# A change to a kernel

A Trainium2 kernel in raw Bass for eight cores. Each change is traced through the code before it is run; then its result is given, and at the end why.

## The inputs

The reference program's inputs, by name, type and shape, before any split over the cores:

~~~text
L0_attn_x: float32 [8, 2048, 2048]
L0_attn_w_project: float32 [6144, 2048]
L0_attn_w_out: float32 [2048, 2048]
L0_ffn_base_w: float32 [2048, 2048]
L0_ffn_base_b: float32 [2048]
L0_ffn_router_w: float32 [8, 2048]
L0_ffn_router_b: float32 [8]
L0_ffn_lora_A: float32 [8, 2048, 16]
L0_ffn_lora_B: float32 [8, 16, 2048]
L1_attn_rms_w: float32 [2048]
L1_attn_A_w: float32 [2048, 2048]
L1_attn_A_b: float32 [2048]
L1_attn_B_w: float32 [2048, 2048]
L1_attn_Ca_w: float32 [2048, 2048]
L1_attn_Cb_w: float32 [2048, 2048]
L1_attn_D_w: float32 [2048, 2048]
L1_attn_out_w: float32 [2048, 2048]
L1_attn_out_b: float32 [2048]
L1_ffn_gate_up_packed: int32 [11264, 256]
L1_ffn_gate_up_scales: float16 [16, 11264]
L1_ffn_down_packed: int32 [2048, 704]
L1_ffn_down_scales: float16 [44, 2048]
~~~

## The kernel

This version passes the check below. Parts that the changes do not touch are left out, as marked.

~~~python
import numpy as np
import ml_dtypes
import concourse.bass as bass
import concourse.mybir as mybir
from concourse.bass_utils import run_bass_kernel_spmd
F32 = mybir.dt.float32
BF16 = mybir.dt.bfloat16
# ... lines 8 to 13 stand in the diff
B = 8
D = 2048
T = 2048
TH = 1024
NCH = 16
NH = 16
HD = 128
EE = 8
ER = 128
IH = 5632
GUO = 11264
# ... lines 25 to 30 stand in the diff
_q = np.arange(IH)
SIGH = 4 * (_q % 1408) + _q // 1408
def _tile_chunks(wT):
# ... lines 34 to 37 left out
def stage_shared(inputs):
    g = {}
    sd, sh = SIGD, SIGH
    wq = np.ascontiguousarray(inputs["L0_attn_w_project"]).T[sd]
    t = np.empty((NH, NCH, 128, 384), np.float32)
    for h in range(NH):
# ... lines 44 to 63 left out
    rowp = np.concatenate([sh, IH + sh])
# ... lines 65 to 67 left out
    g["gusc"] = np.ascontiguousarray(np.repeat(gsc, 32, axis=0).reshape(4, 128, GUO))
    dn16 = np.ascontiguousarray(np.asarray(inputs["L1_ffn_down_packed"])[sd].view(np.int16).T)
    g["dn16"] = np.ascontiguousarray(dn16.reshape(11, 128, D))
# ... lines 71 to 77 stand in the diff
        self.sems = {}
        self.cnt = {}
        self.guards = {}
        self._semctx = []
        self.dma_sems = set()
        base = (nc.sbuf_base + 31) // 32 * 32
        self.freelist = [(base, nc.sbuf_top)]
        self.live = {}
        self.hwm = 0
    def sem(self, name):
        if name not in self.sems:
            g = self.nc.semaphore(name)
            h = g.__enter__()
            self._semctx.append(g)
            self.sems[name] = h
            self.cnt[name] = 0
        return self.sems[name]
    def inc(self, instr, name, k=1):
        instr.then_inc(self.sem(name), k)
        self.cnt[name] += k
        if k >= 16 and k % 16 == 0:
            self.dma_sems.add(name)
        return self.cnt[name]
    def n(self, name):
        self.sem(name)
        return self.cnt[name]
    def w(self, eng, name, val):
        if val > 0:
            eng.wait_ge(self.sem(name), val)
    def dinc(self, instr, name, idx, k=16):
        self.inc(instr, f"{name}_{idx % 2}", k)
    def dw(self, eng, name, idx, k=16):
        eng.wait_ge(self.sem(f"{name}_{idx % 2}"), k * (idx // 2 + 1))
    def dwfull(self, eng, name, total0, total1):
        self.w(eng, f"{name}_0", total0)
        self.w(eng, f"{name}_1", total1)
    def vop(self, instr, name="vch"):
        return self.inc(instr, name, 1)
    def vwait(self, eng, name="vch"):
        self.w(eng, name, self.n(name))
    def sb(self, name, shape, dt):
# ... lines 119 to 121 left out
        nb *= _DTSIZE[dt]
# ... lines 123 to 150 left out
class DQ:
    def __init__(self, kb, ins, scr):
        self.kb = kb
# ... lines 154 to 169 stand in the diff
            return (self.ins["gu16"][wb, :, sl * 512:(sl + 1) * 512],
# ... lines 171 to 177 stand in the diff
            while self.st_i < self.nu and (self.st_i <= self.ld_i - lag or self.ld_i >= self.nu):
                self._store(eng)
# ... lines 180 to 188 stand in the diff
                break
# ... lines 190 to 247 stand in the diff
    for qq in range(4):
        kts = list(range(4 * qq + 4))
        for i in range(0, len(kts), 2):
# ... lines 251 to 257 left out
ATT_GROUPS = _att_sched()
ATT_NG = len(ATT_GROUPS)
# ... lines 260 to 264 left out
for _gi, (_qq, _) in enumerate(ATT_GROUPS):
# ... lines 266 to 268 left out
def build_program(upto=99):
    nc = bass.Bass("TRN2", target_bir_lowering=False)
    ins = {}
    ins["xT"] = nc.dram_tensor("xT", [D, T], F32, kind="ExternalInput").ap()
    ins["wqkv"] = nc.dram_tensor("wqkv", [NH, NCH, 128, 384], F32, kind="ExternalInput").ap()
    for nm in ["woT", "baseT", "OwT", "AwT", "BwT", "CawT", "CbwT", "DwT"]:
        ins[nm] = nc.dram_tensor(nm, [NCH, NCH, 128, 128], F32, kind="ExternalInput").ap()
    for nm, shape in [("base_b", [128, NCH]), ("A_b", [128, NCH]), ("out_b", [128, NCH]),
                      ("rms_w", [128, NCH]), ("routerT", [128, NCH * EE]),
                      ("router_b", [EE, 1]), ("aallT", [128, NCH * ER]), ("ballT", [ER, D])]:
        ins[nm] = nc.dram_tensor(nm, shape, F32, kind="ExternalInput").ap()
    ins["gu16"] = nc.dram_tensor("gu16", [4, 128, GUO], I16, kind="ExternalInput").ap()
    ins["gusc"] = nc.dram_tensor("gusc", [4, 128, GUO], F16, kind="ExternalInput").ap()
    ins["dn16"] = nc.dram_tensor("dn16", [11, 128, D], I16, kind="ExternalInput").ap()
    ins["dnsc"] = nc.dram_tensor("dnsc", [11, 128, D], F16, kind="ExternalInput").ap()
# ... lines 284 to 302 left out
    kb = KB(nc)
    sb, free = kb.sb, kb.free
# ... lines 305 to 324 left out
    dq = DQ(kb, ins, scr)
    blockg = nc.Block()
    block = blockg.__enter__()
    @block.gpsimd
    def _(g):
        for tile, val in [(ONESF, 1.0), (ONESB, 1.0), (CEXPS, RSQ_HD),
                          (CEXPB, EXP_BIAS), (CN2K, 1.0 / D)]:
            kb.inc(g.memset(tile[:], val), "inim", 1)
        for dst, src in [(BBH[:], ins["base_b"]), (OBH[:], ins["out_b"]),
                         (ABH[:], ins["A_b"]), (RWH[:], ins["rms_w"]),
                         (RBH[:], ins["router_b"]), (BAL[:], ins["ballT"]),
                         (AAL[:], ins["aallT"]), (RTW[:], ins["routerT"])]:
            kb.inc(g.dma_start(out=dst, in_=src), "ini", 16)
        kb.inc(g.dma_start(out=IDENT[:].bitcast(U16), in_=c_ident.ap()), "ini", 16)
        kb.inc(g.dma_start(out=IDENTF[:], in_=c_identf.ap()), "ini", 16)
        kb.inc(g.dma_start(out=TRIM[:].bitcast(U16), in_=c_tri.ap()), "ini", 16)
        kb.inc(g.dma_start(out=EMAP[:].bitcast(U16), in_=c_emap.ap()), "ini", 16)
# ... lines 342 to 347 left out
    SQT = sb("SQT", [128, TH], F32)
    TR0 = sb("TR0", [128, TH], F32)
    p_big = kb.ps("p_big", [128, 2048], F32)
    p_m1 = kb.ps("p_m1", [128, 512], F32)
    p_m2 = kb.ps("p_m2", [128, 512], F32)
# ... lines 353 to 358 left out
    def _(sync):
        for hc in range(32):
            kb.w(sync, "f0", 2 * (hc - 1))
            kb.dinc(sync.dma_start(out=XB[hc % 2][:], in_=xsrc(hc)), "xl0", hc)
        dq.pump_sync(sync, 2, lag=99)
    @block.scalar
    def _(s):
        for hc in range(32):
            kb.dw(s, "xl0", hc)
            kb.w(s, "f0", 2 * hc)
            kb.inc(s.activation(SQT[:], XB[hc % 2][:], AF.Square), "sq0", 1)
    @block.vector
    def _(v):
        for hc in range(32):
            th = hc % 2
            kb.dw(v, "xl0", hc)
            v.wait_ge(kb.sem("sq0"), hc + 1)
            if hc < 2:
                i1 = v.tensor_copy(S1A[:, th * TH:(th + 1) * TH], XB[hc % 2][:])
                i2 = v.tensor_copy(S2A[:, th * TH:(th + 1) * TH], SQT[:])
            else:
                i1 = v.tensor_add(S1A[:, th * TH:(th + 1) * TH], S1A[:, th * TH:(th + 1) * TH], XB[hc % 2][:])
                i2 = v.tensor_add(S2A[:, th * TH:(th + 1) * TH], S2A[:, th * TH:(th + 1) * TH], SQT[:])
            kb.inc(i1, "f0", 1)
            kb.inc(i2, "f0", 1)
    @block.tensor
    def _(t):
        t.wait_ge(kb.sem("ini"), INI)
        t.wait_ge(kb.sem("inim"), INIM)
        t.wait_ge(kb.sem("f0"), 64)
        for s4 in range(4):
            i = t.matmul(p_big[:, s4 * 512:(s4 + 1) * 512], ONESF[:],
                         S1A[:, s4 * 512:(s4 + 1) * 512], start=True, stop=True)
        kb.inc(i, "c0t", 1)
        t.wait_ge(kb.sem("c0s"), 1)
        for s4 in range(4):
            i = t.matmul(p_big[:, s4 * 512:(s4 + 1) * 512], ONESF[:],
                         S2A[:, s4 * 512:(s4 + 1) * 512], start=True, stop=True)
        kb.inc(i, "c0t", 1)
    @block.scalar
    def _(s):
        s.wait_ge(kb.sem("c0t"), 1)
        kb.inc(s.activation(M1R[:], p_big[:], AF.Identity, scale=CN2K[:, 0:1]), "c0s", 1)
        s.wait_ge(kb.sem("c0t"), 2)
        kb.inc(s.activation(S2A[:], p_big[:], AF.Identity, scale=CN2K[:, 0:1]), "c0s", 1)
        s.wait_ge(kb.sem("c0v"), 1)
        kb.inc(s.activation(RSTD[:], S1A[:], AF.Sqrt), "c0s", 1)
    @block.vector
    def _(v):
        v.wait_ge(kb.sem("c0s"), 2)
        kb.vop(v.tensor_tensor(S1A[:], M1R[:], M1R[:], AL.mult))
        kb.vwait(v)
        kb.vop(v.tensor_tensor(S2A[:], S2A[:], S1A[:], AL.subtract))
        kb.vwait(v)
        kb.vop(v.tensor_scalar(S2A[:], S2A[:], 1e-5, None, AL.add, AL.bypass))
        kb.vwait(v)
        kb.inc(v.reciprocal(S1A[:], S2A[:]), "c0v", 1)
    @block.sync
    def _(sync):
        for hc in range(32):
            if hc < 2:
                sync.wait_ge(kb.sem("f0"), 64)
                sync.wait_ge(kb.sem("sq0"), 32)
            else:
                kb.w(sync, "a0", hc - 1)
            kb.dinc(sync.dma_start(out=XB[hc % 2][:], in_=xsrc(hc)), "xl0b", hc)
        dq.pump_sync(sync, 4)
    @block.vector
    def _(v):
        v.wait_ge(kb.sem("c0s"), 3)
        for hc in range(32):
            c, th = hc // 2, hc % 2
            kb.dw(v, "xl0b", hc)
            kb.w(v, "a0", hc)
            kb.vop(v.tensor_tensor(TR0[:], XB[hc % 2][:], M1R[:, th * TH:(th + 1) * TH], AL.subtract))
            kb.vwait(v)
            i = v.tensor_tensor(XN0[:, c * T + th * TH:c * T + (th + 1) * TH], TR0[:],
                                RSTD[:, th * TH:(th + 1) * TH], AL.mult)
            kb.inc(i, "a0", 1)
        dq.vec(v, 4)
    free("S1A", "S2A", "SQT", "TR0", "M1R", "RSTD", "XB0", "XB1")
    if upto >= 1:
        OA = sb("OA", [128, NH * T], BF16)
        QT = [sb(f"QT{i}", [128, T], BF16) for i in range(2)]
        KT = [sb(f"KT{i}", [128, T], BF16) for i in range(2)]
        VTF = [sb(f"VTF{i}", [128, T], BF16) for i in range(2)]
        EB = [sb(f"EB{i}", [128, 1024], BF16) for i in range(2)]
        RD = sb("RD", [128, 512], F32)
        @block.gpsimd
        def _(g):
            for h in range(NH):
                kb.w(g, "wqc", h - 1)
                for half in range(2):
# ... lines 452 to 460 stand in the diff
            t.wait_ge(kb.sem("inim"), INIM)
            def qkv_piece(hh, j):
                pi, s4 = j // 4, j % 4
                q = hh * 12 + j
                if j == 0:
                    kb.dw(t, "wq", hh, 32)
# ... lines 467 to 480 left out
            for h in range(NH):
# ... lines 482 to 492 left out
                base_grp = h * ATT_NG
                base_oan = h * 4
                def s_group(gi):
# ... lines 496 to 501 left out
                    for kti, (kt, qs, dg) in enumerate(rec):
                        i = t.matmul(p_big[:, half + kti * 512 + qs: half + (kti + 1) * 512],
# ... lines 504 to 534 left out
        def _(s):
            s.wait_ge(kb.sem("ini"), INI)
            s.wait_ge(kb.sem("inim"), INIM)
            def piece_evac(hh, j):
                q = hh * 12 + j
                pi, s4 = j // 4, j % 4
                dst = [QT, KT, VTF][pi][hh % 2]
# ... lines 542 to 576 left out
        def _(v):
            for h in range(NH):
# ... lines 579 to 582 left out
                for gi, (qq, rec) in enumerate(ATT_GROUPS):
                    if ATT_NMASK[gi]:
                        v.wait_ge(kb.sem("exf"), base_exp + ATT_CUMEXP[gi])
                        for kti, (kt, qs, dg) in enumerate(rec):
                            if dg is None:
                                continue
                            sl = EB[gi % 2][:, kti * 512 + 128 * dg:kti * 512 + 128 * dg + 128]
                            kb.inc(v.tensor_tensor(sl, sl, TRIM[:], AL.mult), "msk", 1)
                    if ATT_QLAST[qq] == gi:
                        v.wait_ge(kb.sem("oco"), base_grp + gi + 1)
                        kb.w(v, "oan", base_oan + qq)
                        kb.vop(v.reciprocal(RD[:], p_m2[:]))
                        kb.vwait(v)
# ... lines 596 to 601 left out
        def _(sync):
            dq.pump_sync(sync, 78)
        OAN_ALL = 4 * NH
    if upto >= 2:
# ... lines 606 to 614 left out
        LGD = sb("LGD", [128, 128], F32)
# ... lines 616 to 622 left out
        def _(g):
            for oc in range(NCH):
                if oc < 2:
                    g.wait_ge(kb.sem("oco"), NH * ATT_NG)
                else:
                    kb.w(g, "ept", 2 * (oc - 1))
                for hf in range(2):
                    kb.inc(g.dma_start(
                        out=WPA[oc % 2][:].rearrange("p (c o) -> p c o", o=128)[:, hf * 8:(hf + 1) * 8],
                        in_=ins["baseT"][oc, hf * 8:(hf + 1) * 8].transpose([1, 0, 2])), f"wp2_{oc % 2}", 16)
                    kb.inc(g.dma_start(
                        out=WPB[oc % 2][:].rearrange("p (c o) -> p c o", o=128)[:, hf * 8:(hf + 1) * 8],
                        in_=ins["woT"][oc, hf * 8:(hf + 1) * 8].transpose([1, 0, 2])), f"wp2_{oc % 2}", 16)
        @block.tensor
        def _(t):
            t.wait_ge(kb.sem("exf"), NH * ATT_TOTEXP)
# ... lines 639 to 651 left out
            t.wait_ge(kb.sem("vtk"), 2 * NH)
# ... lines 653 to 662 left out
            for s4 in range(4):
                i = t.matmul(p_big[:, s4 * 512:(s4 + 1) * 512], EMAP[0:EE, :],
# ... lines 665 to 667 left out
            for c in range(NCH):
                for s4 in range(4):
                    i = t.matmul(p_big[:, s4 * 512:(s4 + 1) * 512], AAL[:, c * ER:(c + 1) * ER],
# ... lines 671 to 674 left out
            for oc in range(NCH):
                kb.dw(t, "wp2", oc, 64)
                for th in range(2):
# ... lines 678 to 681 left out
                    for c in range(NCH):
                        for s2 in range(2):
                            t.matmul(p_big[:, half + s2 * 512:half + (s2 + 1) * 512],
# ... lines 685 to 687 left out
                    for c in range(NCH):
                        for s2 in range(2):
                            t.matmul(p_big[:, half + s2 * 512:half + (s2 + 1) * 512],
# ... lines 691 to 693 left out
                    for s2 in range(2):
                        i = t.matmul(p_big[:, half + s2 * 512:half + (s2 + 1) * 512],
# ... lines 696 to 700 left out
        def _(s):
            s.wait_ge(kb.sem("c2t"), 1)
            kb.inc(s.activation(LG8[0:EE, :], p_big[0:EE, :], AF.Identity, bias=RBH[0:EE, 0:1]), "c2s", 1)
            s.wait_ge(kb.sem("c2v0"), 1)
            for tc in range(NCH):
                i = s.activation(EL8[:, tc * 8:(tc + 1) * 8], LGD[:, tc * 8:(tc + 1) * 8],
                                 AF.Exp, bias=NM1A[:, tc:tc + 1], scale=1.0)
            kb.inc(i, "c2s", 1)
        @block.sync
        def _(sync):
# ... lines 711 to 716 stand in the diff
        @block.scalar
        def _(s):
            for hc in range(32):
                c, th = hc // 2, hc % 2
                s.wait_ge(kb.sem("epv"), hc + 1)
                kb.dinc(s.dma_start(out=scr["x1"].ap()[c * 128:(c + 1) * 128, th * TH:(th + 1) * TH],
                                   in_=X1B[hc % 2][:]), "x1s", hc)
        @block.vector
        def _(v):
            v.wait_ge(kb.sem("c2t"), 2)
            kb.vop(v.tensor_copy(LGD[:], p_m1[:, 0:128]))
            for tc in range(NCH):
                sl = LGD[:, tc * 8:(tc + 1) * 8]
                kb.vwait(v)
                kb.vop(v.reduce_max(COLS[:, 0:1], sl, axis=AX.X))
                kb.vwait(v)
                i = v.tensor_scalar(NM1A[:, tc:tc + 1], COLS[:, 0:1], -1.0, None, AL.mult, AL.bypass)
                kb.vop(i)
            kb.vwait(v)
            kb.inc(v.tensor_copy(MRK[:, 0:1], CN2K[:, 0:1]), "c2v0", 1)
            v.wait_ge(kb.sem("c2s"), 2)
            for half in range(2):
                for j in range(8):
                    tc = half * 8 + j
                    sl = LGD[:, tc * 8:(tc + 1) * 8]
                    kb.vwait(v)
                    kb.vop(v.reduce_max(COLS[:, 0:1], sl, axis=AX.X))
                    kb.vwait(v)
                    kb.vop(v.tensor_single_scalar(TMP8[:], sl, COLS[:, 0:1], AL.is_equal))
                    kb.vwait(v)
                    kb.vop(v.scalar_tensor_tensor(TMP8[:], TMP8[:], -1e9, sl, AL.mult, AL.add))
                    kb.vwait(v)
                    kb.vop(v.reduce_max(COLS[:, 1:2], TMP8[:], axis=AX.X))
                    kb.vwait(v)
                    kb.vop(v.tensor_single_scalar(TMP8[:], sl, COLS[:, 1:2], AL.is_ge))
                    kb.vwait(v)
                    kb.vop(v.tensor_tensor(TMP8[:], TMP8[:], EL8[:, tc * 8:(tc + 1) * 8], AL.mult))
                    kb.vwait(v)
                    kb.vop(v.reduce_sum(COLS[:, 3:4], TMP8[:], axis=AX.X))
                    kb.vwait(v)
                    kb.vop(v.reciprocal(COLS[:, 4:5], COLS[:, 3:4]))
                    kb.vwait(v)
                    i = v.tensor_single_scalar(G2D[:, tc * 8:(tc + 1) * 8], TMP8[:], COLS[:, 4:5], AL.mult)
                    kb.vop(i)
                kb.vwait(v)
# ... lines 762 to 770 left out
            for hc in range(32):
                v.wait_ge(kb.sem("ept"), hc + 1)
                kb.dw(v, "xl2", hc)
                if hc >= 2:
                    kb.dw(v, "x1s", hc - 2)
                half = (hc % 2) * 1024
                oc = hc // 2
                i = v.scalar_tensor_tensor(X1B[hc % 2][:], p_big[:, half:half + 1024],
                                           BBH[:, oc:oc + 1], XB[hc % 2][:], AL.add, AL.add)
                kb.inc(i, "epv", 1)
    if upto >= 3:
# ... lines 782 to 785 left out
        SQT = sb("SQT3", [128, TH], F32)
# ... lines 787 to 797 left out
        def _(s):
            kb.dwfull(s, "x1s", 256, 256)
            kb.dinc(s.dma_start(out=X1B[0][:], in_=x1src(0)), "x1l3", 0)
            kb.dinc(s.dma_start(out=X1B[1][:], in_=x1src(1)), "x1l3", 1)
            for hc in range(32):
                kb.dw(s, "x1l3", hc)
                kb.w(s, "f3", 2 * hc)
                kb.inc(s.activation(SQT[:], X1B[hc % 2][:], AF.Square), "sq3", 1)
                if hc + 2 < 32:
                    kb.w(s, "f3", 2 * (hc + 1))
                    kb.dinc(s.dma_start(out=X1B[hc % 2][:], in_=x1src(hc + 2)), "x1l3", hc + 2)
        @block.vector
        def _(v):
            for hc in range(32):
                th = hc % 2
                kb.dw(v, "x1l3", hc)
                v.wait_ge(kb.sem("sq3"), hc + 1)
                if hc < 2:
                    i1 = v.tensor_copy(S1A[:, th * TH:(th + 1) * TH], X1B[hc % 2][:])
                    i2 = v.tensor_copy(S2A[:, th * TH:(th + 1) * TH], SQT[:])
                else:
                    i1 = v.tensor_add(S1A[:, th * TH:(th + 1) * TH], S1A[:, th * TH:(th + 1) * TH], X1B[hc % 2][:])
# ... lines 820 to 828 stand in the diff
            t.wait_ge(kb.sem("epv"), 32)
            for s4 in range(4):
                i = t.matmul(p_big[:, s4 * 512:(s4 + 1) * 512], ONESF[:],
                             S1A[:, s4 * 512:(s4 + 1) * 512], start=True, stop=True)
            kb.inc(i, "c3t", 1)
            t.wait_ge(kb.sem("c3s"), 1)
            for s4 in range(4):
                i = t.matmul(p_big[:, s4 * 512:(s4 + 1) * 512], ONESF[:],
                             S2A[:, s4 * 512:(s4 + 1) * 512], start=True, stop=True)
            kb.inc(i, "c3t", 1)
        @block.scalar
        def _(s):
            s.wait_ge(kb.sem("c3t"), 1)
            kb.inc(s.activation(M1R[:], p_big[:], AF.Identity, scale=CN2K[:, 0:1]), "c3s", 1)
            s.wait_ge(kb.sem("c3t"), 2)
            kb.inc(s.activation(S2A[:], p_big[:], AF.Identity, scale=CN2K[:, 0:1]), "c3s", 1)
            s.wait_ge(kb.sem("c3v"), 1)
            kb.inc(s.activation(RSTD[:], TR1[:], AF.Sqrt), "c3s", 1)
            s.wait_ge(kb.sem("c3v"), 2)
            kb.inc(s.activation(GZ[:], TR1[:], AF.Sqrt), "c3s", 1)
        @block.vector
        def _(v):
            v.wait_ge(kb.sem("c3s"), 2)
            kb.vop(v.tensor_tensor(S1A[:], M1R[:], M1R[:], AL.mult))
            kb.vwait(v)
            kb.vop(v.tensor_tensor(S2A[:], S2A[:], S1A[:], AL.subtract))
            kb.vwait(v)
            kb.vop(v.tensor_scalar(S1A[:], S2A[:], 1e-5, None, AL.add, AL.bypass))
            kb.vwait(v)
            kb.inc(v.reciprocal(TR1[:], S1A[:]), "c3v", 1)
            v.wait_ge(kb.sem("c3s"), 3)
            kb.vwait(v)
            kb.w(v, "c3v", 1)
            kb.vop(v.tensor_tensor(S2A[:], S2A[:], TR1[:], AL.mult))
            kb.vwait(v)
            kb.vop(v.tensor_scalar(S2A[:], S2A[:], 1e-5, None, AL.add, AL.bypass))
            kb.vwait(v)
            kb.inc(v.reciprocal(TR1[:], S2A[:]), "c3v", 1)
            v.wait_ge(kb.sem("c3s"), 4)
            kb.vwait(v)
            kb.inc(v.tensor_tensor(GZ[:], GZ[:], RSTD[:], AL.mult), "c3v", 1)
            for hc in range(32):
                c, th = hc // 2, hc % 2
                kb.dw(v, "x1l3b", hc)
                kb.w(v, "p3z", hc)
                kb.vop(v.tensor_tensor(TR0[:], X1B[hc % 2][:], M1R[:, th * TH:(th + 1) * TH], AL.subtract))
                if hc >= 2:
                    kb.dw(v, "xn1s", hc - 2)
                kb.vwait(v)
                i = v.tensor_tensor(XN1S[hc % 2][:], TR0[:], RSTD[:, th * TH:(th + 1) * TH], AL.mult)
                kb.inc(i, "p3x", 1)
                i = v.scalar_tensor_tensor(Z[:, c * T + th * TH:c * T + (th + 1) * TH], TR0[:],
                                           RWH[:, c:c + 1], GZ[:, th * TH:(th + 1) * TH],
                                           AL.mult, AL.mult)
                kb.inc(i, "p3z", 1)
            dq.vec(v, 2)
        @block.scalar
        def _(s):
            for hc in range(32):
                if hc < 2:
                    s.wait_ge(kb.sem("f3"), 64)
                    s.wait_ge(kb.sem("sq3"), 32)
                else:
                    kb.w(s, "p3z", hc - 1)
                kb.dinc(s.dma_start(out=X1B[hc % 2][:], in_=x1src(hc)), "x1l3b", hc)
        @block.sync
        def _(sync):
            for hc in range(32):
                c, th = hc // 2, hc % 2
                sync.wait_ge(kb.sem("p3x"), hc + 1)
                kb.dinc(sync.dma_start(out=scr["xn1"].ap()[c * 128:(c + 1) * 128, th * TH:(th + 1) * TH],
                                      in_=XN1S[hc % 2][:]), "xn1s", hc)
            dq.pump_sync(sync, 24)
        free("S1A3", "S2A3", "SQT3", "M1R3", "TR03", "TR13", "WPB0", "WPB1", "RSTD3", "GZ3")
    if upto >= 4:
# ... lines 904 to 914 left out
        def _(g):
            for nn in range(NCH):
                if nn < 2:
                    g.wait_ge(kb.sem("ept"), 32)
                    g.wait_ge(kb.sem("p3z"), 32)
                else:
                    kb.w(g, "p4s", 6 * (nn - 1))
                    kb.w(g, "p4v", 4 * (nn - 1))
                for w in range(5):
                    for hf in range(2):
# ... lines 925 to 932 stand in the diff
            for nn in range(NCH):
                kb.dw(t, "wm", nn, 160)
                for w in range(5):
                    for th in range(2):
                        fi = 10 * nn + 2 * w + th
# ... lines 938 to 943 left out
                        for c in range(NCH):
                            if nn == 0 and w == 0 and th == 0:
                                t.wait_ge(kb.sem("p3z"), 2 * c + 2)
                            for s2 in range(2):
                                i = t.matmul(p_big[:, half + s2 * 512:half + (s2 + 1) * 512],
                                             WM[w][nn % 2][:, c * 128:(c + 1) * 128],
# ... lines 950 to 953 left out
        def _(s):
            for nn in range(NCH):
                for w, th, dst, func, bias in [
                        (0, 0, CAc, AF.Silu, None), (0, 1, CAc, AF.Silu, None),
                        (2, 0, AAc, AF.Sigmoid, ABH), (2, 1, AAc, AF.Sigmoid, ABH),
                        (3, 0, DDc, AF.Sigmoid, None), (3, 1, DDc, AF.Sigmoid, None)]:
                    fi = 10 * nn + 2 * w + th
                    s.wait_ge(kb.sem("p4t"), fi + 1)
                    if nn > 0:
                        kb.w(s, "scn", nn)
                        kb.w(s, "p4y", nn)
                    half = (fi % 2) * 1024
                    kw = {}
                    if bias is not None:
                        kw["bias"] = bias[:, nn:nn + 1]
                    i = s.activation(dst[:, th * 1024:(th + 1) * 1024], p_big[:, half:half + 1024],
                                     func, **kw)
                    kb.inc(i, "p4s", 1)
                if nn >= 1:
                    s.wait_ge(kb.sem("p4y"), nn)
                    kb.dinc(s.dma_start(out=scr["y"].ap()[(nn - 1) * 128:nn * 128, :],
                                        in_=YB[(nn - 1) % 2][:]), "ys", nn - 1)
        @block.vector
        def _(v):
            for nn in range(NCH):
                if nn > 0:
                    kb.w(v, "scn", nn)
                for w, th in [(1, 0), (1, 1), (4, 0), (4, 1)]:
# ... lines 982 to 984 left out
                    if w == 1:
                        v.wait_ge(kb.sem("p4s"), 6 * nn + th + 1)
# ... lines 987 to 989 left out
                    else:
                        v.wait_ge(kb.sem("p4s"), 6 * nn + 4 + th + 1)
                        i = v.scalar_tensor_tensor(UUc[:, th * 1024:(th + 1) * 1024],
                                                   p_big[:, half:half + 1024], 1.0,
                                                   DDc[:, th * 1024:(th + 1) * 1024], AL.mult, AL.mult)
                    kb.inc(i, "p4v", 1)
                dq.vec(v, 2)
                v.wait_ge(kb.sem("p4s"), 6 * nn + 4)
                kb.w(v, "p4v", 4 * nn + 4)
                i = v.tensor_tensor_scan(HHc[:], AAc[:], UUc[:], 0.0, AL.mult, AL.add)
                kb.inc(i, "scn", 1)
                if nn >= 2:
                    kb.dw(v, "ys", nn - 2)
                kb.w(v, "scn", nn + 1)
                i = v.scalar_tensor_tensor(YB[nn % 2][:], HHc[:], 1.0, CCc[:], AL.mult, AL.mult)
                kb.inc(i, "p4y", 1)
                dq.vec(v, 1)
        @block.scalar
        def _(s):
            s.wait_ge(kb.sem("p4y"), NCH)
            kb.dinc(s.dma_start(out=scr["y"].ap()[(NCH - 1) * 128:NCH * 128, :],
                                in_=YB[(NCH - 1) % 2][:]), "ys", NCH - 1)
        @block.sync
        def _(sync):
            dq.pump_sync(sync, 30)
    if upto >= 5:
# ... lines 1016 to 1020 left out
        def _(sync):
            sync.wait_ge(kb.sem("p4y"), NCH)
            for c in range(NCH):
                kb.dw(sync, "ys", c)
                kb.inc(sync.dma_start(out=YTl[c][:],
                                      in_=scr["y"].ap()[c * 128:(c + 1) * 128, :]), "yl", 16)
            sync.wait_ge(kb.sem("p4t"), 160)
            kb.dwfull(sync, "xn1s", 256, 256)
            for c in range(NCH):
                kb.inc(sync.dma_start(out=XN0[:, c * T:(c + 1) * T],
                                      in_=scr["xn1"].ap()[c * 128:(c + 1) * 128, :]), "xn1l", 16)
        @block.gpsimd
        def _(g):
            for oc in range(NCH):
                if oc < 2:
                    g.wait_ge(kb.sem("ept"), 2 * NCH)
                else:
                    kb.w(g, "p5t", 2 * (oc - 1))
                for hf in range(2):
# ... lines 1040 to 1046 stand in the diff
            t.wait_ge(kb.sem("p4v"), 64)
            t.wait_ge(kb.sem("yl"), 16 * NCH)
            for oc in range(NCH):
                kb.dw(t, "wo5", oc, 32)
                for th in range(2):
# ... lines 1052 to 1055 left out
                    for c in range(NCH):
                        for s2 in range(2):
                            i = t.matmul(p_big[:, half + s2 * 512:half + (s2 + 1) * 512],
# ... lines 1059 to 1063 left out
        def _(s):
            for hc in range(32):
# ... lines 1066 to 1071 left out
                kb.dinc(s.dma_start(out=XN1S[hc % 2][:],
                                    in_=scr["xn1"].ap()[c * 128:(c + 1) * 128, th * TH:(th + 1) * TH]),
                        "p5l", hc)
                kb.dinc(s.dma_start(out=X1B[hc % 2][:], in_=x1src(hc)), "p5l", hc)
                if hc >= 2:
                    ph, pc, pt = hc - 2, (hc - 2) // 2, (hc - 2) % 2
                    kb.dinc(s.dma_start(out=scr["p1"].ap()[pc * 128:(pc + 1) * 128, pt * TH:(pt + 1) * TH],
                                        in_=P1S[ph % 2][:]), "p1st", ph)
        @block.vector
        def _(v):
            for hc in range(32):
                oc = hc // 2
                v.wait_ge(kb.sem("p5t"), hc + 1)
                kb.dw(v, "p5l", hc, 32)
                if hc >= 2:
                    kb.dw(v, "p1st", hc - 2)
                half = (hc % 2) * 1024
                kb.vop(v.scalar_tensor_tensor(P1S[hc % 2][:], p_big[:, half:half + 1024],
                                              OBH[:, oc:oc + 1], XN1S[hc % 2][:], AL.add, AL.add))
                kb.vwait(v)
                i = v.tensor_add(P1S[hc % 2][:], P1S[hc % 2][:], X1B[hc % 2][:])
                kb.inc(i, "p5v", 1)
                dq.vec(v, 1)
        @block.scalar
        def _(s):
            for hc in range(30, 32):
                c, th = hc // 2, hc % 2
                s.wait_ge(kb.sem("p5v"), hc + 1)
# ... lines 1100 to 1109 stand in the diff
        WG6 = [sb(f"WG6{i}", [128, NCH * 256], BF16) for i in range(2)]
        WGU6 = [sb(f"WGU6{i}", [128, NCH * 256], BF16) for i in range(2)]
        WD6 = [sb(f"WD6{i}", [128, 11 * 512], BF16) for i in range(2)]
        SG6 = sb("SG6", [128, 512], BF16)
        YF = sb("YF", [128, NCH * 512], BF16)
        SQ6 = sb("SQ6", [128, 512], F32)
        S2F = sb("S2F", [128, 512], F32)
        GF = sb("GF", [128, 512], F32)
        P1B = [sb(f"P1B{i}", [128, 512], F32) for i in range(2)]
        X2B = [sb(f"X2B{i}", [128, 512], F32) for i in range(2)]
        @block.sync
# ... lines 1121 to 1127 stand in the diff
                    if tq > 0 and 2 <= g2 <= 17:
                        sdc = g2 - 2
                        sli = (tq - 1) * 16 + sdc
                        sync.wait_ge(kb.sem("p6x2"), sli + 1)
                        kb.dinc(sync.dma_start(out=out[sdc * 128:(sdc + 1) * 128, (tq - 1) * 512:tq * 512],
# ... lines 1133 to 1152 left out
        def _(t):
            t.wait_ge(kb.sem("xn1l"), 16 * NCH)
            for tq in range(4):
                tb = tq * 512
                for g2 in range(22):
                    li = tq * 22 + g2
                    kb.dw(t, "wg6", li, 64)
                    for j in range(2):
                        gi6 = li * 2 + j
                        kb.w(t, "p6gs", gi6)
                        kb.w(t, "hqv", gi6)
                        for c in range(NCH):
                            i = t.matmul(p_m1[:, 0:512],
# ... lines 1166 to 1169 left out
                        for c in range(NCH):
                            i = t.matmul(p_m2[:, 0:512],
# ... lines 1172 to 1175 left out
                for dg in range(4):
                    for kq in range(4):
                        di = tq * 16 + dg * 4 + kq
                        kb.dw(t, "wd6", di, 16)
                        if kq == 0:
                            t.wait_ge(kb.sem("hqv"), 44 * (tq + 1))
                            for dc4 in range(4):
                                fli = tq * 16 + dg * 4 + dc4
                                kb.w(t, "p6sq", fli - 3)
                        for ch in range(11):
                            for dc4 in range(4):
                                i = t.matmul(p_big[:, dc4 * 512:(dc4 + 1) * 512],
                                             WD6[di % 2][:, ch * 512 + dc4 * 128:ch * 512 + dc4 * 128 + 128],
# ... lines 1189 to 1195 left out
        def _(s):
            kb.dwfull(s, "p1st", 256, 256)
            kb.dinc(s.dma_start(out=P1B[0][:], in_=scr["p1"].ap()[0:128, 0:512]), "p1l6", 0)
            kb.dinc(s.dma_start(out=P1B[1][:], in_=scr["p1"].ap()[128:256, 0:512]), "p1l6", 1)
            for tq in range(4):
                for og in range(44):
                    gi6 = tq * 44 + og
                    if tq > 0 and og % 2 == 0 and 4 <= og <= 34:
# ... lines 1204 to 1206 left out
                        kb.dinc(s.dma_start(out=P1B[pdc % 2][:],
                                            in_=scr["p1"].ap()[pdc * 128:(pdc + 1) * 128,
                                                               ptq * 512:(ptq + 1) * 512]),
# ... lines 1210 to 1225 stand in the diff
                kb.inc(s.activation(GF[:], S2F[:], AF.Sqrt), "p6s2", 1)
            for li in range(3 * 16 + 2, 64):
                dc = li % 16
                kb.w(s, "p6x2", li - 1)
                kb.dinc(s.dma_start(out=P1B[dc % 2][:],
# ... lines 1231 to 1233 left out
        def _(v):
            def x2_chunk(li):
                dc, ltq = li % 16, li // 16
                kb.dw(v, "p1l6", li)
                if li >= 2:
                    kb.dw(v, "outs", li - 2)
                v.wait_ge(kb.sem("p6s2"), ltq + 1)
                kb.vwait(v)
                kb.vop(v.scalar_tensor_tensor(X2B[dc % 2][:], YF[:, dc * 512:(dc + 1) * 512], 1.0,
                                              GF[:], AL.mult, AL.mult))
                kb.vwait(v)
                i = v.tensor_add(X2B[dc % 2][:], X2B[dc % 2][:], P1B[dc % 2][:])
                kb.inc(i, "p6x2", 1)
            for tq in range(4):
                for og in range(44):
                    gi6 = tq * 44 + og
                    if og == 0 and tq > 0:
                        v.wait_ge(kb.sem("p6dk"), 16 * tq)
# ... lines 1252 to 1258 stand in the diff
                for fi16 in range(16):
                    v.wait_ge(kb.sem("p6sq"), tq * 16 + fi16 + 1)
                    if fi16 == 0:
                        kb.w(v, "p6s2", tq)
                        i = v.tensor_copy(S2F[:], SQ6[:])
                    else:
                        i = v.tensor_add(S2F[:], S2F[:], SQ6[:])
                    kb.inc(i, "p6sf", 1)
                v.wait_ge(kb.sem("p6st"), tq + 1)
                kb.vwait(v)
                kb.vop(v.tensor_scalar(S2F[:], p_st[:, 0:512], 1.0 / D, 1e-6, AL.mult, AL.add))
                kb.vwait(v)
# ... lines 1271 to 1274 left out
        def _(sync):
            for dc in range(NCH):
                li = 3 * 16 + dc
                sync.wait_ge(kb.sem("p6x2"), li + 1)
# ... lines 1279 to 1294 stand in the diff
            sync.wait_ge(kb.sem(nm), kb.cnt[nm])
    blockg.__exit__(None, None, None)
    for g in kb._semctx[::-1]:
# ... lines 1298 to 1319 left out
~~~

## The check

Each version is built for the chip and then run in the instruction-level simulator with its race detector on. The run must end, and the outputs must be finite and agree with the reference within bounds. A version can fail by a data race, a semaphore race, a deadlock, NaN or inf, wrong values, a read of memory that it has not written, or a refusal by the build. The simulator fills memory that was never written with NaN and refuses most reads of bytes that still belong to an earlier tile.

## Change 1, to the kernel above

~~~diff
--- before.py
+++ after.py
@@ -8,6 +8,7 @@
 F16 = mybir.dt.float16
 I16 = mybir.dt.int16
 U16 = mybir.dt.uint16
+U32 = mybir.dt.uint32
 AL = mybir.AluOpType
 AF = mybir.ActivationFunctionType
 AX = mybir.AxisListType
@@ -25,6 +26,7 @@
 NGC = 44
 RSQ_HD = float(1.0 / np.sqrt(128.0))
 EXP_BIAS = -4.0
+WSC = 16384.0
 BF = np.dtype(ml_dtypes.bfloat16)
 _p = np.arange(D)
 SIGD = 4 * (_p % 512) + _p // 512
@@ -71,7 +73,7 @@
     dsc = np.asarray(inputs["L1_ffn_down_scales"])[:, sd]
     g["dnsc"] = np.ascontiguousarray(np.repeat(dsc, 32, axis=0).reshape(11, 128, D))
     return g
-_DTSIZE = {F32: 4, BF16: 2, F16: 2, I16: 2, U16: 2}
+_DTSIZE = {F32: 4, BF16: 2, F16: 2, I16: 2, U16: 2, U32: 4}
 class KB:
     def __init__(self, nc):
         self.nc = nc
@@ -154,16 +156,14 @@
         self.units = [("gu", wb, sl) for wb in range(4) for sl in range(22)] + \
                      [("dn", wb, sl) for wb in range(11) for sl in range(4)]
         self.nu = len(self.units)
-        self.ld_i = self.sc_i = self.vec_i = self.st_i = 0
+        self.ld_i = self.vec_i = self.st_i = 0
         self.ins = ins
         self.scr = scr
         self.pk = [kb.sb(f"dq_pk{i}", [128, 512], I16) for i in range(2)]
-        self.sc = [kb.sb(f"dq_sc{i}", [128, 512], F32) for i in range(2)]
-        self.out = kb.sb("dq_out", [128, 4 * 512], BF16)
-        self.t0 = kb.sb("dq_t0", [128, 512], I16)
-        self.t1 = kb.sb("dq_t1", [128, 512], I16)
-        self.t2 = kb.sb("dq_t2", [128, 512], I16)
-        self.t3 = kb.sb("dq_t3", [128, 512], I16)
+        self.sc = [kb.sb(f"dq_sc{i}", [128, 512], F16) for i in range(2)]
+        self.out = [kb.sb(f"dq_out{i}", [128, 2 * 512], BF16) for i in range(2)]
+        self.mag = [kb.sb(f"dq_mag{i}", [128, 256], U32) for i in range(2)]
+        self.sgn = [kb.sb(f"dq_sgn{i}", [128, 256], U32) for i in range(2)]
     def _src(self, u):
         kind, wb, sl = u
         if kind == "gu":
@@ -171,7 +171,7 @@
                     self.ins["gusc"][wb, :, sl * 512:(sl + 1) * 512])
         return (self.ins["dn16"][wb, :, sl * 512:(sl + 1) * 512],
                 self.ins["dnsc"][wb, :, sl * 512:(sl + 1) * 512])
-    def pump_sync(self, eng, n, lag=1):
+    def pump_sync(self, eng, n, lag=2):
         kb = self.kb
         for _ in range(n):
             progressed = False
@@ -180,9 +180,10 @@
                 progressed = True
             if self.ld_i < self.nu:
                 i = self.ld_i
-                kb.w(eng, "dq_v", (i - 1) * 4)
-                pk_src, _ = self._src(self.units[i])
-                kb.dinc(eng.dma_start(out=self.pk[i % 2][:], in_=pk_src), "dq_pk", i)
+                kb.w(eng, "dq_v", (i - 1) * 2)
+                pk_src, sc_src = self._src(self.units[i])
+                kb.dinc(eng.dma_start(out=self.pk[i % 2][:], in_=pk_src), "dq_ld", i)
+                kb.dinc(eng.dma_start(out=self.sc[i % 2][:], in_=sc_src), "dq_ld", i)
                 self.ld_i += 1
                 progressed = True
             if not progressed:
@@ -190,58 +191,53 @@
     def _store(self, eng):
         kb = self.kb
         i = self.st_i
-        eng.wait_ge(kb.sem("dq_v"), (i + 1) * 4)
         kind, wb, sl = self.units[i]
         scrt = self.scr["wgu"] if kind == "gu" else self.scr["wdn"]
         ncols = GUO if kind == "gu" else D
         R = 4 if kind == "gu" else 11
-        off = wb * 128 * ncols + sl * 512
-        dst = bass.AP(scrt, off, [[ncols, 128], [R * 128 * ncols, 4], [1, 512]])
-        srcap = self.out[:].rearrange("p (j o) -> p j o", j=4)
-        kb.inc(eng.dma_start(out=dst, in_=srcap), "dq_st", 16)
+        for p in range(2):
+            off = wb * 128 * ncols + sl * 512 + 2 * p * R * 128 * ncols
+            dst = bass.AP(scrt, off, [[ncols, 128], [R * 128 * ncols, 2], [1, 512]])
+            eng.wait_ge(kb.sem("dq_v"), 2 * i + p + 1)
+            kb.inc(eng.dma_start(out=dst, in_=self.out[p][:].rearrange("p (j o) -> p j o", j=2)),
+                   f"dq_st_{p}", 16)
         self.st_i += 1
-    def sc_loads(self, eng, n):
-        kb = self.kb
-        for _ in range(n):
-            if self.sc_i >= self.nu:
-                return
-            i = self.sc_i
-            kb.w(eng, "dq_v", (i - 1) * 4)
-            _, sc_src = self._src(self.units[i])
-            kb.dinc(eng.dma_start(out=self.sc[i % 2][:], in_=sc_src), "dq_sc", i)
-            self.sc_i += 1
     def vec(self, v, n):
         kb = self.kb
         for _ in range(n):
             if self.vec_i >= self.nu:
                 return
             i = self.vec_i
-            kb.dw(v, "dq_pk", i)
-            kb.dw(v, "dq_sc", i)
-            kb.w(v, "dq_st", 16 * i)
-            W16, S = self.pk[i % 2], self.sc[i % 2]
-            O = self.out
-            for jp in range(4):
-                sh = 4 * jp - 6
-                kb.w(v, "dq_v", 4 * i + jp)
-                kb.vwait(v)
-                if sh < 0:
-                    kb.vop(v.tensor_scalar(self.t0[:], W16[:], -sh, 0x1C0, AL.logical_shift_left, AL.bitwise_and))
-                else:
-                    kb.vop(v.tensor_scalar(self.t0[:], W16[:], sh, 0x1C0, AL.logical_shift_right, AL.bitwise_and))
-                kb.vop(v.tensor_scalar(self.t1[:], W16[:], 4 * jp + 3, 15, AL.logical_shift_right, AL.logical_shift_left))
-                kb.vwait(v)
-                kb.vop(v.tensor_single_scalar(self.t2[:], self.t0[:], 64, AL.is_ge))
-                kb.vwait(v)
-                kb.vop(v.scalar_tensor_tensor(self.t2[:], self.t2[:], 16064, self.t0[:], AL.mult, AL.add))
-                kb.vop(v.tensor_single_scalar(self.t3[:], self.t0[:], 128, AL.is_ge))
-                kb.vwait(v)
-                kb.vop(v.scalar_tensor_tensor(self.t2[:], self.t3[:], 64, self.t2[:], AL.mult, AL.add))
-                kb.vwait(v)
-                kb.vop(v.tensor_tensor(self.t3[:], self.t2[:], self.t1[:], AL.bitwise_or))
-                kb.vwait(v)
-                i2 = v.tensor_tensor(O[:, jp * 512:(jp + 1) * 512], self.t3[:].bitcast(BF16), S[:], AL.mult)
-                kb.inc(i2, "dq_v", 1)
+            kb.dw(v, "dq_ld", i, 32)
+            words = self.pk[i % 2][:].bitcast(U32)
+            S = self.sc[i % 2]
+            for p in range(2):
+                kb.w(v, "dq_v", 2 * i + p)
+                for q in range(2):
+                    jp = 2 * p + q
+                    if jp < 3:
+                        kb.vop(v.tensor_scalar(self.mag[q][:], words, 9 - 4 * jp, 0x0E000E00,
+                                               AL.logical_shift_left, AL.bitwise_and))
+                        kb.vop(v.tensor_scalar(self.sgn[q][:], words, 12 - 4 * jp, 0x80008000,
+                                               AL.logical_shift_left, AL.bitwise_and))
+                    else:
+                        kb.vop(v.tensor_scalar(self.mag[q][:], words, 3, 0x0E000E00,
+                                               AL.logical_shift_right, AL.bitwise_and))
+                        kb.vop(v.tensor_single_scalar(self.sgn[q][:], words, 0x80008000, AL.bitwise_and))
+                base = kb.n("vch") - 4
+                for q in range(2):
+                    kb.w(v, "vch", base + 2 * q + 2)
+                    kb.vop(v.tensor_tensor(self.mag[q][:], self.mag[q][:], self.sgn[q][:], AL.bitwise_or))
+                if i > 0:
+                    v.wait_ge(kb.sem(f"dq_st_{p}"), 16 * i)
+                for q in range(2):
+                    kb.w(v, "vch", base + 5 + q)
+                    ob = self.out[p][:, q * 512:(q + 1) * 512]
+                    w = v.tensor_tensor(ob, self.mag[q][:].bitcast(F16), S[:], AL.mult)
+                    if q == 0:
+                        kb.vop(w)
+                    else:
+                        kb.inc(w, "dq_v", 1)
             self.vec_i += 1
 def _att_sched():
     groups = []
@@ -452,9 +448,6 @@
                     src = ins["wqkv"][h, half * 8:(half + 1) * 8, :, :].transpose([1, 0, 2])
                     dst = WQH[h % 2][:].rearrange("p (c o) -> p c o", o=384)[:, half * 8:(half + 1) * 8]
                     kb.dinc(g.dma_start(out=dst, in_=src), "wq", h, 16)
-                if h >= 1:
-                    dq.sc_loads(g, 8 if h == 1 else 5)
-            dq.sc_loads(g, 6)
         @block.tensor
         def _(t):
             t.wait_ge(kb.sem("ini"), INI)
@@ -711,6 +704,7 @@
             for hc in range(32):
                 if hc < 2:
                     sync.wait_ge(kb.sem("a0"), 32)
+                    sync.wait_ge(kb.sem("oco"), NH * ATT_NG)
                 else:
                     kb.w(sync, "epv", hc - 1)
                 kb.dinc(sync.dma_start(out=XB[hc % 2][:], in_=xsrc(hc)), "xl2", hc)
@@ -820,9 +814,6 @@
                     i2 = v.tensor_add(S2A[:, th * TH:(th + 1) * TH], S2A[:, th * TH:(th + 1) * TH], SQT[:])
                 kb.inc(i1, "f3", 1)
                 kb.inc(i2, "f3", 1)
-        @block.gpsimd
-        def _(g):
-            dq.sc_loads(g, 3)
         @block.tensor
         def _(t):
             t.wait_ge(kb.sem("f3"), 64)
@@ -925,8 +916,6 @@
                         kb.inc(g.dma_start(
                             out=WM[w][nn % 2][:].rearrange("p (c o) -> p c o", o=128)[:, hf * 8:(hf + 1) * 8],
                             in_=ins[WKEYS[w]][nn, hf * 8:(hf + 1) * 8].transpose([1, 0, 2])), f"wm_{nn % 2}", 16)
-                if nn >= 1:
-                    dq.sc_loads(g, 3)
         @block.tensor
         def _(t):
             t.wait_ge(kb.sem("c3v"), 3)
@@ -1040,7 +1029,6 @@
                     kb.inc(g.dma_start(
                         out=WPA[oc % 2][:].rearrange("p (c o) -> p c o", o=128)[:, hf * 8:(hf + 1) * 8],
                         in_=ins["OwT"][oc, hf * 8:(hf + 1) * 8].transpose([1, 0, 2])), f"wo5_{oc % 2}", 16)
-                dq.sc_loads(g, 2)
         @block.tensor
         def _(t):
             t.wait_ge(kb.sem("p4s"), 96)
@@ -1100,10 +1088,11 @@
                 kb.dinc(s.dma_start(out=scr["p1"].ap()[c * 128:(c + 1) * 128, th * TH:(th + 1) * TH],
                                     in_=P1S[hc % 2][:]), "p1st", hc)
         DQST = dq.nu * 16
+        assert dq.st_i == dq.vec_i == dq.ld_i == dq.nu
     if upto >= 6:
         free("X1B0", "X1B1", "XN1S0", "XN1S1", "P1S0", "P1S1", "YB0", "YB1",
-             "dq_pk0", "dq_pk1", "dq_sc0", "dq_sc1", "dq_out",
-             "dq_t0", "dq_t1", "dq_t2", "dq_t3",
+             "dq_pk0", "dq_pk1", "dq_sc0", "dq_sc1", "dq_out0", "dq_out1",
+             "dq_mag0", "dq_mag1", "dq_sgn0", "dq_sgn1",
              "WPA0", "WPA1", *[f"YT{c}" for c in range(NCH)])
         XN1R = XN0
         HQ = sb("HQ", [128, NGC * 512], BF16)
@@ -1121,7 +1110,8 @@
         def _(sync):
             sync.wait_ge(kb.sem("p5t"), 2 * NCH)
             kb.dwfull(sync, "p1st", 256, 256)
-            sync.wait_ge(kb.sem("dq_st"), DQST)
+            sync.wait_ge(kb.sem("dq_st_0"), DQST)
+            sync.wait_ge(kb.sem("dq_st_1"), DQST)
             for tq in range(4):
                 for g2 in range(22):
                     li = tq * 22 + g2
@@ -1210,16 +1200,16 @@
                                 "p1l6", pli)
                     s.wait_ge(kb.sem("p6g"), gi6 + 1)
                     kb.w(s, "hqv", gi6)
-                    kb.inc(s.activation(SG6[:], p_m1[:, 0:512], AF.Silu), "p6gs", 1)
+                    kb.inc(s.activation(SG6[:], p_m1[:, 0:512], AF.Silu, scale=WSC), "p6gs", 1)
                 for dgi in range(4):
                     s.wait_ge(kb.sem("p6dk"), tq * 16 + (dgi + 1) * 4)
                     for dc4 in range(4):
                         fli = tq * 16 + dgi * 4 + dc4
                         i = s.activation(YF[:, (dgi * 4 + dc4) * 512:(dgi * 4 + dc4 + 1) * 512],
-                                         p_big[:, dc4 * 512:(dc4 + 1) * 512], AF.Copy)
+                                         p_big[:, dc4 * 512:(dc4 + 1) * 512], AF.Copy, scale=WSC)
                         kb.inc(i, "p6ys", 1)
                         kb.w(s, "p6sf", fli)
-                        i = s.activation(SQ6[:], p_big[:, dc4 * 512:(dc4 + 1) * 512], AF.Square)
+                        i = s.activation(SQ6[:], p_big[:, dc4 * 512:(dc4 + 1) * 512], AF.Square, scale=WSC)
                         kb.inc(i, "p6sq", 1)
                 s.wait_ge(kb.sem("p6v2"), tq + 1)
                 kb.w(s, "p6x2", 16 * tq)
@@ -1252,7 +1242,7 @@
                     v.wait_ge(kb.sem("p6gs"), gi6 + 1)
                     v.wait_ge(kb.sem("p6u"), gi6 + 1)
                     i = v.scalar_tensor_tensor(HQ[:, og * 512:(og + 1) * 512],
-                                               p_m2[:, 0:512], 1.0, SG6[:], AL.mult, AL.mult)
+                                               p_m2[:, 0:512], WSC, SG6[:], AL.mult, AL.mult)
                     kb.inc(i, "hqv", 1)
                     if tq > 0 and og % 2 == 1 and og < 32:
                         x2_chunk((tq - 1) * 16 + og // 2)
@@ -1279,16 +1269,6 @@
                 kb.dinc(sync.dma_start(out=out[dc * 128:(dc + 1) * 128, 3 * 512:4 * 512],
                                        in_=X2B[dc % 2][:]), "outs", li)
             kb.dwfull(sync, "outs", 16 * 32, 16 * 32)
-    while dq.st_i < dq.nu or dq.vec_i < dq.nu or dq.sc_i < dq.nu or dq.ld_i < dq.nu:
-        @block.gpsimd
-        def _(g):
-            dq.sc_loads(g, 6)
-        @block.vector
-        def _(v):
-            dq.vec(v, 6)
-        @block.sync
-        def _(sync):
-            dq.pump_sync(sync, 6)
     @block.sync
     def _(sync):
         for nm in sorted(kb.dma_sems):
~~~

### Trace

**Step 1. Hunks in order.**
- Lines 8, 25, 71: `U32`, `WSC = 16384.0` and a size entry for `U32`.
- `DQ.__init__`: `sc` becomes F16, `out` becomes two tiles of 1024 BF16, and `mag`/`sgn` U32 pairs replace `t0`..`t3`. `sc_i` goes.
- `pump_sync`: default lag goes 1 to 2. Packed words and scales both load from sync on `dq_ld_0/1`. The load wait becomes `(i - 1) * 2`.
- `_store`: two DMAs per unit, on `dq_st_0` and `dq_st_1`.
- `sc_loads` is removed with all its gpsimd calls.
- `vec`: new bit arithmetic; `dq_v` counts 2 per unit.
- xl2 loads: an added wait on `oco`.
- After phase 5: an assert. Stage 6: new free names, two store waits, `WSC` in four places. The closing catch-up loop is removed.

**Step 2. Is the bit arithmetic right?** For nibble jp the magnitude sits at bits 4jp..4jp+2 of each half-word. A left shift by 9, 5, 1 (jp 0, 1, 2) or a right shift by 3 (jp 3) puts it at bits 9..11, the mask `0x0E000E00`. The sign goes to bit 15 by shifts 12, 8, 4, 0. Bits that cross from the low half to the high half are masked off. As F16, bit 9 is the top mantissa bit and bits 10-11 the low exponent: code 1 is 2^-15, code 2 is 2^-14, code 7 is 1.5·2^-12. Times 16384 these are 0.5, 1, 6, the values that the old 16064/64 arithmetic built. Both masks fit 24 significant bits, so they are exact as fp32 values too; the Trainium skill on Vector scalar operands says a bit-vector immediate is a raw pattern and shifts are exact on the lane.

**Step 3. Is `WSC` applied once per projection?** Gate: Silu with `scale=WSC`. Up: `p_m2 * WSC * SG6`. Down: `AF.Copy, scale=WSC`, and Square with the same scale before squaring. Both YF and its squared sum are restored, so the values agree.

**Step 4. Scale loads without gpsimd.** The source `gusc` is F16 and the tile is now F16, so no cast is left; the Trainium skill's DMA page ties casts to GpSimd only. Load i adds 32 to `dq_ld_{i%2}`, and `kb.dw(v, "dq_ld", i, 32)` waits 32·(i//2+1). The next load of that parity, i+2, waits `dq_v` ≥ 2(i+1), so unit i has consumed both pieces. No increments are mixed.

**Step 5. Hazards within `vec`.** Four ops give `base+1..base+4`. The OR for q=0 waits base+2, for q=1 base+4; the products wait base+5 and base+6. The next pass rewrites `mag[0]` after `kb.w(v, "dq_v", 2 * i + p)`, set by the q=1 product behind the q=0 product on a queue the skill calls strict FIFO. `out[p]` of unit i waits `dq_st_p` ≥ 16·i, so store i-1 has landed.

**Step 6. Store addresses.** The offset `2 * p * R * 128 * ncols` plus two blocks of `R*128*ncols` covers the old four blocks. Bounds are unchanged.

**Step 7. Space.** Per partition the old set was 2048+4096+4096+4096 = 14336 bytes; the new is 2048+2048+4096+2048+2048 = 12288. It shrinks, and the free names match the new tiles.

**Step 8. Can the pump starve `vec`? First trips.** `pump_sync(sync, 2, lag=99)` loads 0 and 1, so ld=2, st=0. `pump_sync(sync, 4)` runs store 0/load 2, store 1/load 3, store 2/load 4, store 3/load 5, ending ld=6, st=4. `dq.vec(v, 4)` does units 0..3; unit 3 needs load 3 and store 2, both issued. This closes.

**Step 9. Attention trips.** `pump_sync(sync, 78)` starts at ld=6. A middle trip, ld=40: `st_i <= ld_i - lag` stores unit 38, then load 40 waits `dq_v` ≥ 78, units 0..38. Unit 39 needs load 39 and store 38: available. The last trip has ld=83: store 81, load 83. The call ends at ld=84, st=82. Store 82 is not issued here. With the old lag of 1 the last trip stored 82 as well.

**Step 10. Which units does VectorE run before sync pumps again?** Unit i waits `v.wait_ge(kb.sem(f"dq_st_{p}"), 16 * i)`. Unit 82 needs 1312 = 82·16, which stores 0..81 supply. Unit 83 needs 1328, which needs store 82. The `vec` calls in attention stand in left-out lines, so the count must be bounded from the passing code. There, store 82 stood in the same 78-trip pump and waited `dq_v` ≥ 83·4, ahead of the xl2 loads that VectorE needs for `epv`; hence at least 83 units ran before that. Scale loads up to then were 8 + 14·5 + 6 = 84, so at most 84 ran. The sync loads also total 2+4+78 = 84, and a regular 5 per head over 16 heads after the first 4 gives 84. A count of 83 would need an uneven last head.

**Step 11. Unit 83 followed.** If it runs in attention, VectorE waits `dq_st_0` ≥ 1328 with 1312 posted. Sync has moved to the xl2 loop: it waits `a0`, then the new `oco`, loads hc 0 and 1, and at hc=2 waits `epv` ≥ 1. `epv` is raised by VectorE in phase 2, behind the blocked unit. Store 82 comes only in `pump_sync(sync, 24)` of phase 3, behind this loop and the `xn1s` stores. Neither queue can move: a cycle.

**Step 12. Remaining places.** The added `oco` wait is met by TensorE in attention; it orders XB reuse but issues no store. Later pumps: 24 trips reach ld=108, st=106; of the 30 in phase 4, 24 reach ld=132 and the 25th stores through 131. Phase 3 and 4 `vec` calls number 2 + 48, enough from 83 or 84. The assert counts trace-time indices, all clamped at 132, and would not see the cycle. The removed catch-up loop had nothing left to do.

**Step 13. Weighing.** Arithmetic, scaling, load counts and space hold. The deciding place is lag 2 against a single `out[p]` per pass at the end of attention: one unit's store is held back past a phase that needs VectorE. The printed totals point to 84 units there, so a deadlock on unit 83 is the forecast; the doubt is that the exact call count is in a left-out line.

Verdict before the run: it deadlocks (chance of passing: 35 in 100).

### Result

The version deadlocked.

~~~text
DeadlockException: Deadlock detected!
simulate(): machine quiescent with 5 timeline(s) still parked — deadlock:
  Core 0: SP waits for DVE, DVE waits for SP.
  Core 0: SP is stuck at I-15309 (EventSemaphore, just before kernel.py:710): epv (Sem136) is 0 and must be >= 1. DVE I-15808 (TensorScalarPtr, kernel.py:772) would add 1, but comes 391 instructions after I-12278, where DVE is stuck; 31 more instructions would add to it.
  Core 0: DVE is stuck at I-12278 (EventSemaphore, just before kernel.py:236): dq_st_0 (Sem116) is 1312 and must be >= 1328. SP I-16691 (DMACopy, kernel.py:202) would add 16, but comes 126 instructions after I-15309, where SP is stuck; 49 more instructions would add to it.
  Core 0: PE is stuck at I-13032 (EventSemaphore, just before kernel.py:652): c2v (Sem135) is 0 and must be >= 1. DVE I-15651 (TensorCopy, kernel.py:756) would add 1, but comes 234 instructions after I-12278, where DVE is stuck; 5 more instructions would add to it.
  Core 0: ACT is stuck at I-15284 (EventSemaphore, just before kernel.py:699): c2v0 (Sem137) is 0 and must be >= 1. DVE I-15504 (TensorCopy, kernel.py:730) would add 1, but comes 87 instructions after I-12278, where DVE is stuck.
  Core 0: PL is stuck at I-12876 (EventSemaphore, just before kernel.py:623): ept (Sem132) is 0 and must be >= 2. PE I-13188 (Matmult, kernel.py:688) would add 1, but comes 156 instructions after I-13032, where PE is stuck; 31 more instructions would add to it.
~~~

## Trying a fix

Steps 9 to 11 found this fault. The message confirms them: DVE sits in unit 83, whose wait is 16·83 = 1328 on `dq_st_0`, with 1312 posted by stores 0 to 81. SP holds store 82 behind the xl2 loop, where `epv` is 0.

~~~diff
--- before.py
+++ after.py
@@ -595,4 +595,5 @@
         def _(sync):
             dq.pump_sync(sync, 78)
+            dq._store(sync)
         OAN_ALL = 4 * NH
     if upto >= 2:
~~~

Store 82 now precedes the xl2 loop. It needs unit 82, whose load and store 81 are already issued, so it closes no cycle. The next pump starts at ld=84, st=83, loads 84, then stores 83; it still ends at st=106, and phase 4 finishes all 132. Lag 2 and the tile sizes stay. The main doubt is a race, from the new tile placement, or a numerical fault that the deadlock hid. Chance of passing: 86 in 100.

The patched version passed the check.

The run confirms that issuing store 82 before the xl2 loop closes the cycle, and that no race or wrong value stood behind it; the patched version was not run on a chip. The patch cures the fault. The xl2 loads now also wait for unit 82; lag 2 stays the default. `dq.pump_sync(sync, 78, lag=1)` would be another place to mend, untried.

## Why change 1 failed

The rule is that each queue executes its waits in program order, so an increment that the other queue needs before it can raise a count has to stand before the wait for that count. Before the change the default `lag=1` gave this: the last attention trip tested 82 ≤ 82 and issued the store of unit 82 ahead of the xl2 loop. A chip would hang as well (not run): both waits are real semaphore waits, and the Trainium skill on hangs lists an unsatisfiable set of waits as a cause.

The trace in hindsight. The forecast was right. Step 9 decided it, with "The call ends at ld=84, st=82", and step 11 followed unit 83 into the cycle.

Step 10 rested on left-out lines: the attention `vec` calls are unseen, so 83 or 84 units stayed open, and "a regular 5 per head" was a guess. The result settles that DVE had entered unit 83 before it raised `c2v0`. The message's one plus 49 remaining increments of `dq_st_0` are the 50 stores 82 to 131 that step 12 implies. The deadlocked run did not test the arithmetic of steps 2 and 3; the patched version, which keeps those lines and passes, supports it.

To carry over. When a change raises the lag of a load and store pump shared between queues, compute which store is the last one issued at the end of each pump call, and check that the consumer does not need the next store before it raises a count for which the pumping queue waits ahead of that store.
